# A change to a kernel

A Trainium2 kernel in raw Bass. Each change is traced through the code before it is run; then its result is given, and at the end why.

## The inputs

The reference program's inputs, by name, type and shape:

~~~text
L0_attn_hidden_states: float32 [1, 1024, 256]
L0_attn_q_proj_w: float32 [3072, 256]
L0_attn_kv_a_proj_w: float32 [128, 256]
L0_attn_kv_a_ln_w: float32 [64]
L0_attn_kv_b_proj_w: float32 [4096, 64]
L0_attn_o_proj_w: float32 [256, 2048]
L0_ffn_router_weight: float32 [64, 256]
L0_ffn_gate_up_proj: float32 [64, 256, 192]
L0_ffn_down_proj: float32 [64, 96, 256]
L1_attn_w_f: float32 [256, 256]
L1_attn_w_i: float32 [256, 256]
L1_attn_w_v: float32 [256, 256]
L1_attn_w_q: float32 [256, 256]
L1_attn_w_ro: float32 [256, 256]
L1_attn_w_aux: float32 [256, 256]
L1_attn_w_up: float32 [256, 256]
L1_attn_w_gate: float32 [256, 256]
L1_attn_w_down: float32 [256, 256]
L1_attn_init_state: float32 [256]
L1_ffn_router_w: float32 [256, 8]
L1_ffn_w1: float32 [8, 256, 1024]
L1_ffn_w2: float32 [8, 512, 256]
L1_ffn_w_gate: float32 [256, 1024]
L1_ffn_w_up: float32 [256, 1024]
L1_ffn_w_down: float32 [1024, 256]
~~~

## The kernel

This version passes the check below. Parts that the changes do not touch are left out, as marked.

~~~python
import concourse.bass as bass
from concourse import mybir
from contextlib import ExitStack
P = 128
T, HID = 1024, 256
TILES = T // P
HC = HID // P
HEADS, NOPE, ROPE, VDIM, RANK = 16, 128, 64, 128, 64
QDIM = NOPE + ROPE
PAIRS = HEADS // 2
LN_EPS, RMS_EPS = 1e-5, 1e-6
BANK = 512
MASKED = -1e30
E0, TOP0, CAP, I0 = 64, 8, 128, 96
SLOTS = E0 * CAP
ROW = HID + 2 * TOP0
E1, TOP1, I1, SH = 8, 2, 512, 1024
QUAD = 4
SETS = HEADS // QUAD
GROUPS = TILES * SETS
# ... lines 21 to 23 left out
BLOCKS = T * TOP1 // P + E1 - 1
ROWS_ZEROED = SLOTS // T
EARLY = TOP0 // 2
KEY = T * E0
IN_ADVANCE = 16
IDLE_START = 10
ZEROINGS = ROWS_ZEROED + -(-BLOCKS * P // (T // 2))
def build(nc, x, xT, wq, wq_ropeT, wkv_aT, kv_ln, wkv_b, woT, router0T, gate_up0, down0, w_in, init_state,
# ... lines 32 to 36 left out
    with ctx:
        def sb(name, shape, dt=f32):
            return ctx.enter_context(nc.sbuf_tensor(name, shape, dt))
        def sem(name):
            return ctx.enter_context(nc.semaphore(name))
        def carve(area):
            at = [0]
            def cut(*dims):
# ... lines 45 to 51 left out
                elif len(dims) == 3:
# ... lines 53 to 55 left out
        area1 = sb("area1", [P, HEADS * T])
        area2 = sb("area2", [P, 4 * HC * T])
        area3 = sb("area3", [P, 8192])
        area4 = sb("area4", [P, 6144])
        cutA2, cutA3, cutB4 = carve(area2), carve(area3), carve(area4)
        cutB3, cutC2, cutC3, cutD3, cutD4 = (carve(a) for a in (area3, area2, area3, area3, area4))
        ident = sb("ident", [P, P])
        ident_bf = sb("ident_bf", [P, P], bf16)
# ... lines 64 to 68 left out
        xT_in = cutA2(HC, T)
        sq = cutA2(TILES, RANK)
        keys = cutA2(TILES, P)
        xT_hi = sb("xT_hi", [P, HC, T], f32r)
        xT_lo = sb("xT_lo", [P, HC, T], f32r)
        wkv_a = cutA3(HC, P)
        lnw = sb("lnw", [P, RANK])
        wkb = cutA3(HEADS, RANK)
        wq_h = cutA3(2, HID)
        wv_h = cutA3(2, 2, RANK)
        wo_h = cutA3(2, HID)
        weff = cutA3(2, HC, P)
        weff_hi = sb("weff_hi", [P, 2, HC, P], f32r)
# ... lines 82 to 87 stand in the diff
        q_his = [q_hi[:]] + [weff_hi[:, u] for u in range(2)]
        q_los = [q_lo[:]] + [weff_lo[:, u] for u in range(2)]
# ... lines 90 to 92 left out
        kT_hi = sb("kT_hi", [P, T], f32r)
        kT_lo = sb("kT_lo", [P, T], f32r)
        neg_max = sb("neg_max", [P, 4])
# ... lines 96 to 102 stand in the diff
        stats = sb("stats", [P, 6])
        mv = sb("mv", [P, TILES, 2])
# ... lines 105 to 111 left out
        zero_rows = area4[:, 6144 - T:]
# ... lines 113 to 146 left out
        first_gu = cutC1(IN_ADVANCE * HC * 2 * I0).rearrange("p (e c n) -> p e c n", e=IN_ADVANCE, c=HC)
        first_dn = cutC1(IN_ADVANCE, HID)[0:I0]
# ... lines 149 to 166 left out
        cutE3 = carve(area3[:, TILES * HID + HC * T:])
        xd = carve(area3[:, TILES * HID:TILES * HID + HC * T])(2, HID)
# ... lines 169 to 172 left out
        iota_b = sb("iota_b", [P, BLOCKS])
# ... lines 174 to 188 left out
        own_cmp = sb("own_cmp", [P, BLOCKS, E1])
        owner = sb("owner", [P, BLOCKS])
        owner_i = sb("owner_i", [P, BLOCKS], i32)
        sl1 = sb("sl1", [P, TILES, TOP1])
        slot1 = sb("slot1", [P, TILES, TOP1], i32)
        weight1 = sb("weight1", [P, TILES, TOP1])
# ... lines 195 to 201 stand in the diff
        pT = [ctx.enter_context(nc.psum_tensor(f"probsT_ps{u}", [P, BANK], f32)) for u in range(2)]
        misc = ctx.enter_context(nc.psum_tensor("misc_ps", [P, BANK], f32))
        acc = ctx.enter_context(nc.psum_tensor("acc_ps", [P, BANK], f32))
        ctx_ps = misc
        def out_of(n):
            return seat_of("out", n)[:, 0:HID]
# ... lines 208 to 216 stand in the diff
            sem(n) for n in ("q_half", "q_split", "scores_ready", "max_ready", "probs_ready"))
        pT_ps, hi_done, lo_done, ctx_step, ctx_copied, rinv_done, out_ready, out_read = (
            sem(n) for n in ("pT_ps", "hi_done", "lo_done", "ctx_step", "ctx_copied", "rinv_done", "out_ready",
                             "out_read"))
        dve_w, dve_ln = sem("dve_w"), sem("dve_ln")
# ... lines 222 to 229 stand in the diff
        sent = [sem(f"sent0_{u}") for u in range(2)]
        last_sends = sem("last_sends")
        consts0, route_step, exp_ready, exp_done, winv_done = (
            sem(n) for n in ("consts0", "route_step", "exp_ready", "exp_done", "winv_done"))
        ld_gu = [sem(f"ld_gu{u}") for u in range(RING // 2)]
        ld_xe = [sem(f"ld_xe{u}") for u in range(RING // 2)]
        moved = [sem(f"moved{u}") for u in range(RING)]
        sent_last = moved[0:TOP0]
        ld_even_row = sem("ld_even_row")
        xeT_ps, xeT_done, gu_ready, silu_done, h_done, ye_ps, ye_done = (
            sem(n) for n in ("xeT_ps", "xeT_done", "gu_ready", "silu_done", "h_done", "ye_ps", "ye_done"))
        (ld_wc, combined, comb_step, x2_done, x2T_psd, x2T_done, fi_ready, vq_ready,
         ug_ready, gates_done, mid_step, z_done, r_done, lu_done, mix_ready, mix_read, x3_done) = (
            sem(n) for n in ("ld_wc", "combined", "comb_step", "x2_done", "x2T_psd",
                             "x2T_done", "fi_ready", "vq_ready", "ug_ready", "gates_done", "mid_step", "z_done",
                             "r_done", "lu_done", "mix_ready", "mix_read", "x3_done"))
        gath = [sem(f"gath{u}") for u in range(2)]
        gath_early = [sem(f"gath_early{u}") for u in range(2)]
        ld_first = sem("ld_first")
        early_summed, sum_step = sem("early_summed"), sem("sum_step")
        (ld_w1, ld_sh, ld_router1, x3T_ps, x3T_done, lg1_ready, d_step, ch1_done, pl1_ready, slots1_ready,
         sent1, tanh1, consts1, gs_ready, gs_silu, hs_done, sh_ready, sh_read, last_go) = (
            sem(n) for n in ("ld_w1", "ld_sh", "ld_router1", "x3T_ps", "x3T_done", "lg1_ready", "d_step",
                             "ch1_done", "pl1_ready", "slots1_ready", "sent1", "tanh1", "consts1", "gs_ready",
                             "gs_silu", "hs_done", "sh_ready", "sh_read", "last_go"))
        ld_w2 = [sem(f"ld_w2_{u}") for u in range(2)]
        ld_xd = [sem(f"ld_xd{u}") for u in range(2)]
        st_yd = [sem(f"st_yd{u}") for u in range(2)]
        (xdT_ps, xdT_half, xdT_done, w1_half, w1_split, w1_used, sgd_done, hd_done, hdT_ps, hdT_done, yd_ps, yd_done,
         final_step, result_done) = (
            sem(n) for n in ("xdT_ps", "xdT_half", "xdT_done", "w1_half", "w1_split", "w1_used", "sgd_done", "hd_done", "hdT_ps", "hdT_done", "yd_ps",
                             "yd_done", "final_step", "result_done"))
        st_out = [sem(f"st_out{u}") for u in range(2)]
        rec_ps = [[half[0], half[1], half[2]], [half[3], pT[0], pT[1]]]
        passed = sem("passed")
        root_done = sem("root_done")
        shw_half, shw_split, x3T_half, x3T_split = (sem(n) for n in ("shw_half", "shw_split", "x3T_half", "x3T_split"))
# ... lines 267 to 282 left out
        def await_weights(eng, e):
            if e < IN_ADVANCE:
                eng.wait_ge(ld_first, 8 * IN_ADVANCE)
            else:
                eng.wait_ge(ld_gu[e % RING // 2], 2 * turn(e - IN_ADVANCE, e % RING))
# ... lines 288 to 297 left out
        def blocks_two(eng, body):
            body(0, 0)
            body(1, 1)
            with eng.Fori(1, BLOCKS // 2) as i:
                for u in range(2):
                    body(2 * i + u, u)
            body(BLOCKS - 1, 0)
        def w1_chunk(eng, i):
            e = eng.value_load(owner_i[0:1, bass.ds(i, 1)], min_val=0, max_val=E1 - 1)
            return [w1_s[:, bass.ds(e * (HC * 2 * I1) + (c * 2 * I1 + part * I1), I1)]
# ... lines 308 to 317 left out
        def tile_of(G):
            return G // SETS
        def blocks_to(G):
            q, g = divmod(G, SETS)
            return SETS * q * (q + 1) // 2 + g * (q + 1)
        def steps_at(G, place):
            if not 0 <= G < GROUPS:
# ... lines 325 to 328 left out
            return [blocks_to(G) + k for k in steps_at(G, place) if k <= tile_of(G)]
        route_places = {(2, 6): "rows", (3, 0): "logits", (3, 4): "place"}
# ... lines 331 to 337 stand in the diff
        for G in range(GROUPS + 1):
            for spot in range(8):
# ... lines 340 to 345 stand in the diff
        tenants += [(what, TILES - 1) for what in route_places.values()]
        def seat(what, n):
            return tenants.index((what, n))
        LENT = pT + [acc, half[3]] + half[0:3]
        long_rows = seat("block", blocks_to(SHORT // QUAD - 2))
        tail = seat("block", blocks_to(GROUPS - 1))
        def seats_in_turn():
            seats, at = [], 0
            for k in range(len(tenants)):
                banks_now = 4 if k < long_rows else 3 if k < tail else 7
                at = at % banks_now
                seats.append(at)
# ... lines 358 to 360 left out
        def seat_of(what, n):
            return LENT[seats[seat(what, n)]]
# ... lines 363 to 389 left out
        def head_slots(body):
            for G in range(GROUPS + 2):
                for i in range(QUAD):
                    body(G, i, QUAD * G + i)
        @block.sync
        def _(sp):
            sp.dma_start(xT_in[:], xT.rearrange("(c p) t -> p c t", p=P)).then_inc(ld_xT, 16)
            sp.dma_start(wkv_a[:], wkv_aT.rearrange("(c p) n -> p c n", p=P)).then_inc(ld_kv, 16)
            sp.dma_start(wkb[:], wkv_b.rearrange("(h a p) r -> a p h r", a=2, p=P)[0]).then_inc(ld_head[0], 16)
            sp.dma_start(lnw[:], bass.AP(kv_ln.tensor, 0, [[0, P], [1, RANK]])).then_inc(ld_head[1], 16)
# ... lines 400 to 403 left out
            def load_head(h, u):
                sp.dma_start(wq_h[:, u, :], wq_v[0:P, h, :]).then_inc(ld_head[u], 16)
                sp.dma_start(weff[:, u, :, RANK:], wr_v[:, :, h, :]).then_inc(ld_head[u], 16)
                sp.dma_start(wv_h[:, u], wv_v[:, h, :].unsqueeze(1).broadcast_to([P, 2, RANK])).then_inc(ld_head[u], 16)
# ... lines 408 to 411 left out
            with sp.Fori(1, PAIRS) as j:
                for u in range(2):
                    sp.wait_ge(wvo_ps, 2 * j - 1 + u)
                    sp.wait_ge(weff_split, 2 * j - 1 + u)
                    for dst, src in ((wq_h[:, u, :], wq_v[0:P, bass.ds(2 * j + u, 1), :]),
                                     (weff[:, u, :, RANK:], wr_v[:, :, bass.ds(2 * j + u, 1), :]),
                                     (wv_h[:, u], wv_v[:, bass.ds(2 * j + u, 1), :].broadcast_to([P, 2, RANK])),
                                     (wo_h[:, u, :], wo_v[:, bass.ds(2 * j + u, 1), :])):
                        sp.dma_start(dst, src).then_inc(ld_head[u], 16)
            sp.dma_start(router0[:], router0T.rearrange("(c p) e -> p c e", p=P)).then_inc(ld_x, 16)
            sp.wait_ge(consts0, 1)
# ... lines 423 to 459 stand in the diff
                    sp.wait_ge(ye_ps, e + 2 - RING)
                sp.dma_start(gu_w[:, u:u + 2], gate_up0[:, bass.ds(e, 2)]).then_inc(ld_gu[u // 2], 16)
                sp.dma_start(dn_w[:, u:u + 2, :], down0[:, bass.ds(e, 2), :]).then_inc(ld_gu[u // 2], 16)
            def load_rows(e, u):
                if past(e, RING):
                    sp.wait_ge(xeT_ps, e + 2 - RING)
                    sp.wait_ge(home_done, e + 2 - RING)
# ... lines 467 to 474 stand in the diff
            sp.dma_start(router1_s[:], router1.rearrange("(c p) e -> p c e", p=P)).then_inc(ld_router1, 16)
# ... lines 476 to 478 left out
            sp.wait_ge(pT_ps, blocks_to(GROUPS))
# ... lines 480 to 486 left out
            for e in range(RING, IN_ADVANCE + RING, 2):
                load_rows(e, e % RING)
                if e < 2 * RING:
                    load_weights(IN_ADVANCE + e - RING, e % RING)
            with sp.Fori(1 + IN_ADVANCE // RING, E0 // RING) as i:
# ... lines 492 to 494 left out
            homes_v = ye_d[SLOTS:, :].rearrange("(t p k) n -> t p (k n)", p=P, k=TOP0)
# ... lines 496 to 528 left out
            def load_block(i, u):
                if past(i, 2):
                    sp.wait_ge(xdT_ps, i - 1)
                sp.dma_start(xd[:, u, :], xd_v[:, bass.ds(i, 1), :]).then_inc(ld_xd[u], 16)
# ... lines 533 to 535 left out
            def load_w2(i, u):
                sp.sem_inc(passed, 1)
                e = sp.value_load(owner_i[0:1, bass.ds(i, 1)], min_val=0, max_val=E1 - 1)
                if past(i, 2):
                    sp.wait_ge(yd_ps, i - 1)
                sp.dma_start(w2_b[:, u:u + 1], w2[:, bass.ds(e, 1)]).then_inc(ld_w2[u], 16)
            def load_step(i, u):
                if before(i, BLOCKS - 1):
# ... lines 544 to 550 left out
            with sp.Fori(1, BLOCKS // 2) as i:
                for u in range(2):
                    load_step(2 * i + u, u)
            load_step(BLOCKS - 1, 0)
# ... lines 555 to 560 left out
        def _(pool):
            pool.memset(ident[:], 0.0).then_inc(made, 1)
            pool.memset(causal[:], 0.0).then_inc(made, 1)
            pool.memset(minus_half[:], -0.5).then_inc(made, 1)
            pool.wait_ge(made, 3)
            pool.affine_select(out=ident[:], in_=ident[:], compare_op=ALU.not_equal, fill=1.0, base=0,
                               pattern=[[-1, P]], channel_multiplier=1).then_inc(made, 1)
# ... lines 568 to 579 stand in the diff
                      allow_small_or_imprecise_dtypes=True).then_inc(consts0, 1)
            pool.wait_ge(consts0, 3)
            pool.tensor_scalar(by_expert, iota_e[:], 1.0 - KEY, float(E0 * KEY), ALU.mult, ALU.add).then_inc(consts0, 1)
            pool.iota(iota_b[:], pattern=[[1, BLOCKS]], base=0, channel_multiplier=0,
                      allow_small_or_imprecise_dtypes=True).then_inc(consts1, 1)
            pool.iota(iota_r[:], pattern=[[P, TILES]], base=0, channel_multiplier=0,
                      allow_small_or_imprecise_dtypes=True).then_inc(consts1, 1)
# ... lines 587 to 595 stand in the diff
            pool.tensor_tensor(rms[:], ms[:], minus_half[:], ALU.pow).then_inc(dve_step, 1)
            def split_q(m):
                qt, h = divmod(2 * m, HEADS)
                two = qT[:, h * T:(h + 2) * T].rearrange("p (h t) -> p h t", h=2)[:, :, qt * P:(qt + 1) * P]
# ... lines 600 to 603 left out
                pool.tensor_tensor(q_los[m % 3], two, q_his[m % 3].bitcast(f32), ALU.subtract).then_inc(q_split, 1)
            def rstd_of(k, s=0):
                pool.wait_ge(var_done, k + 1)
# ... lines 607 to 613 stand in the diff
                pool.wait_ge(exp_done, t + 1)
                pool.indirect_dma_start(xe_d, bass.IndirectOffsetOnAxis(send_i[:, t, k:k + 1], 0), x1_rows[:, t, :],
# ... lines 616 to 621 left out
            def pool_slot(G, i, n):
                if n % 2 == 0 and n // 2 + 3 < TILES * PAIRS:
                    split_q(n // 2 + 3)
                if i == 1:
                    for g in outs_at(G):
# ... lines 627 to 633 stand in the diff
                if SETS + 2 <= G < GROUPS and (G % SETS, i) == (2, 0):
                    rstd_of(tile_of(G) - 1)
# ... lines 636 to 640 left out
            def send_home(e, u):
                hold(pool, ye_done, e + 1)
                hold(pool, home_done, e + 2 - u % 2)
                pool.indirect_dma_start(ye_d, bass.IndirectOffsetOnAxis(home_i[:, u:u + 1], 0),
                                        ye[:, u, :], None).then_inc(moved[u], 16)
            pool.wait_ge(zeroed, 16 * ZEROINGS)
# ... lines 647 to 677 left out
            pool.wait_ge(st_yd[0], 16 * (BLOCKS - BLOCKS // 2))
            pool.wait_ge(st_yd[1], 16 * (BLOCKS // 2))
            for t in range(TILES):
                for k in range(TOP1):
                    pool.indirect_dma_start(last_rows[:, t, k, :], None, yd_d,
                                            bass.IndirectOffsetOnAxis(slot1[:, t, k:k + 1], 0)).then_inc(moved[t], 16)
# ... lines 684 to 686 left out
        def _(act):
# ... lines 688 to 690 left out
            def weff_copy(h, u):
                act.wait_ge(weff_ps, h + 1)
                act.copy(weff[:, u, :, 0:RANK],
                         pT[u][:, 0:HC * RANK].rearrange("p (c r) -> p c r", c=HC)).then_inc(weff_f32, 1)
            def q_copy(h, u):
                hold(act, qT_ps, h + 1)
                act.activation(qT[:, bass.ds(h * T, T)], banks[u][:], ACT.Copy,
# ... lines 698 to 701 left out
            with act.Fori(1, PAIRS) as j:
# ... lines 703 to 707 left out
            def exp_probs(n):
# ... lines 709 to 712 left out
                if row_before(n) >= 0:
                    act.wait_ge(pT_ps, blocks_to(row_before(n) // QUAD + 1))
                if n >= 3 * QUAD:
                    act.wait_ge(rinv_done, n // QUAD - 2)
                s, k = stat_of(n)
                act.activation(row_of(n)[:, 0:L], score_bank(n)[:, 0:L], ACT.Exp, bias=neg_max[:, n % 4:n % 4 + 1],
                               accum_out=rsum[:, s, k:k + 1]).then_inc(probs_ready, 1)
            def copy_hi(b):
                act.wait_ge(pT_ps, b + 1)
                if b >= 3:
                    act.wait_ge(ctx_step, b - 2)
                act.activation(pT_hi[b % 3], seat_of("block", b)[:], ACT.Copy).then_inc(hi_done, 1)
# ... lines 725 to 730 stand in the diff
                    act.wait_ge(logits_done, t)
                act.copy(x1T[:], seat_of("rows", t)[:, 0:HID].rearrange("p (c n) -> p c n", c=HC)).then_inc(x1T_done, 1)
            def exp_choices(t):
                act.wait_ge(exp_ready, t + 1)
                act.activation(exps[:, t, :], top_v[:, t, 1:], ACT.Exp, accum_out=wsum[:, t:t + 1]).then_inc(exp_done, 1)
            for n in range(AHEAD):
                exp_probs(n)
            def act_slot(G, i, n):
                for place in (2 * i, 2 * i + 1):
                    if route_at(G, place) == "rows":
# ... lines 741 to 746 stand in the diff
                    exp_probs(m)
                if SETS + 2 <= G < GROUPS and (G % SETS, i) == (3, 3):
# ... lines 749 to 756 left out
            def expert_out(e, u):
# ... lines 758 to 760 left out
                act.wait_ge(home_done, e + 2 - u % 2)
# ... lines 762 to 767 left out
            def copy_x2T(t, u):
                act.wait_ge(x2T_psd, t + 1)
                act.copy(x2T[:, u], x1T_ps_c).then_inc(x2T_done, 1)
                hold(act, x2_done, t + 1)
                act.activation(x1_flat[:, bass.ds(t * ROW, HID)], x2[:, u, :], ACT.Copy).then_inc(x2T_done, 1)
# ... lines 773 to 796 left out
            def round_weights(n):
# ... lines 798 to 800 left out
                for m, w in enumerate((sh_g, sh_u)):
                    act.copy(shw_hi[:, n % 2, m], w[:, :, k * P:(k + 1) * P]).then_inc(shw_half, 1)
# ... lines 803 to 808 left out
            for c in range(HC):
                act.wait_ge(x3T_ps, c + 1)
                act.copy(x3T[:, c, 0:BANK], half[2 * c]).then_inc(x3T_done, 1)
# ... lines 812 to 814 left out
            act.copy(x3T[:, 0, BANK:], half[1]).then_inc(x3T_done, 1)
# ... lines 816 to 834 left out
            def block_T(i, u):
# ... lines 836 to 838 left out
                act.copy(xdT_hi[:, u], x1T_ps_c).then_inc(xdT_half, 1)
            def round_w1(i, chunks, js):
                for j in js:
                    if past(i, 1):
                        act.wait_ge(w1_used, CHUNKS * (i - 1) + j + 1)
                    act.copy(w1_hi[j], chunks[j]).then_inc(w1_half, 1)
            def block_out(i, u):
# ... lines 846 to 848 left out
                act.copy(yd[:, u, :], acc[:, 0:HID]).then_inc(yd_done, 1)
                act.wait_ge(yd_done, i + 1)
                act.dma_start(yd_v[:, bass.ds(i, 1), :], yd[:, u, :]).then_inc(st_yd[u], 16)
# ... lines 852 to 863 left out
            def block_steps(i, u):
                ahead = before(i, BLOCKS - 2)
# ... lines 866 to 870 left out
                if before(i, BLOCKS - 1):
# ... lines 872 to 874 left out
                if not before(i, BLOCKS - 2):
                    if before(i, BLOCKS - 1):
                        act.wait_ge(w1_used, CHUNKS * BLOCKS)
                    round_weights(SC + i - (BLOCKS - 2))
# ... lines 879 to 881 left out
            with act.Fori(1, BLOCKS // 2 - 1) as i:
                for u in range(2):
                    block_steps(2 * i + u, u)
            for i in range(BLOCKS - 3, BLOCKS):
# ... lines 886 to 892 stand in the diff
        @block.vector
        def _(dve):
            dve.wait_ge(ld_xT, 16)
# ... lines 896 to 907 left out
            def wvo_copy(m):
                hold(dve, wvo_ps, 2 * m + 2)
                for b in range(2):
                    ins = dve.tensor_copy(wvo[b * RANK:(b + 1) * RANK, bass.ds(m * HID, HID)],
                                          misc[b * RANK:(b + 1) * RANK, b * HID:(b + 1) * HID])
# ... lines 913 to 917 left out
            dve.tensor_scalar(ms[:], ms[:], 1.0 / RANK, RMS_EPS, ALU.mult, ALU.add).then_inc(dve_step, 1)
            split_weff(0, 0, 0)
            split_weff(1, 1, 0)
            dve.tensor_copy(keys[:, :, RANK:], kv_ps[:, :, RANK:]).then_inc(keys_done, 1)
            dve.wait_ge(dve_step, 3)
            dve.wait_ge(ld_head[1], 16 + 64)
            for t in range(TILES):
                dve.scalar_tensor_tensor(keys[:, t, 0:RANK], kv_ps[:, t, 0:RANK], rms[:, t:t + 1], lnw[:],
# ... lines 926 to 938 left out
            with dve.Fori(2, PAIRS) as j:
# ... lines 940 to 946 left out
            def copy_lo(b):
                dve.wait_ge(pT_ps, b + 1)
                dve.wait_ge(hi_done, b + 1)
                dve.tensor_tensor(pT_lo[b % 3], seat_of("block", b)[:], pT_hi[b % 3].bitcast(f32),
# ... lines 951 to 959 stand in the diff
                    dve.wait_ge(out_ready, g - 2)
                for b, other in ((0, 1), (1, 0)):
                    mine_, its = (slice(k * RANK, (k + 1) * RANK) for k in (b, other))
# ... lines 963 to 966 left out
            def add_out(g):
                t, first = g // SETS, g % SETS == 0
# ... lines 969 to 987 left out
            def attention_variance(t):
                dve.wait_ge(out_read, (t + 1) * SETS)
# ... lines 990 to 992 left out
            def read_logits(t):
                dve.wait_ge(logits_done, t + 1)
                dve.tensor_copy(logits, seat_of("logits", t)[:, 0:E0]).then_inc(logits_read, 1)
# ... lines 996 to 1020 left out
            def assign(t):
# ... lines 1022 to 1024 left out
                dve.tensor_tensor(place, seat_of("place", t)[:, 0:E0], by_expert, ALU.add).then_inc(place_read, 1)
# ... lines 1026 to 1042 left out
            dve.tensor_copy(latent[:, :, 0:RANK], keys[:, :, 0:RANK]).then_inc(keys_done, 1)
# ... lines 1044 to 1098 left out
            dve.reciprocal(wsum[:], wsum[:]).then_inc(winv_done, 1)
# ... lines 1100 to 1109 left out
            def find_mine(e, u):
# ... lines 1111 to 1113 left out
                if past(e, 2):
                    dve.wait_ge(home_done, e)
                shape = [P, 2, TOP0]
                for a, test in enumerate((ALU.is_equal, ALU.is_lt)):
                    dve.tensor_tensor(mine[:, a], xe[:, u:u + 2, HID:HID + TOP0],
                                      iota_e[:, bass.ds(e, 2)].unsqueeze(2).broadcast_to(shape), test).then_inc(home_step, 2)
                dve.wait_ge(home_step, 5 * e + 2)
                dve.tensor_tensor(mine[:, 0, :, 1:], mine[:, 0, :, 1:], xe[:, u:u + 2, HID + TOP0 + 1:],
                                  ALU.mult).then_inc(home_step, 2)
            def find_home(e, u):
                dve.wait_ge(home_step, 5 * e + 6)
# ... lines 1125 to 1127 left out
                dve.tensor_reduce(hw[:, :, u:u + 2], mine, AX.X, ALU.add).then_inc(home_step, 2)
                dve.wait_ge(home_step, 5 * e + 8)
                dve.tensor_tensor(hw[:, 1, u:u + 2], hw[:, 1, u:u + 2], xe[:, u:u + 2, HID + TOP0],
# ... lines 1131 to 1137 stand in the diff
            find_home(0, 0)
            gated(0, 0)
            for e in range(E0):
# ... lines 1141 to 1146 left out
                elif e % 2 and e + 1 < E0:
                    find_home(e + 1, (e + 1) % RING)
            def combine(t, u):
# ... lines 1150 to 1161 left out
                dve.scalar_tensor_tensor(y_odd, y_even, wsum[:, bass.ds(t, 1)], x1_flat[:, bass.ds(t * ROW, HID)],
# ... lines 1163 to 1165 left out
            def combine_first():
                dve.wait_ge(ld_first, 8 * IN_ADVANCE + 16)
# ... lines 1168 to 1202 left out
            def add_mix(t, u):
# ... lines 1204 to 1207 left out
                dve.tensor_tensor(y[:], acc[:, 0:HID], x1_flat[:, bass.ds(t * ROW, HID)], ALU.add).then_inc(mix_read, 1)
# ... lines 1209 to 1250 left out
            dve.tensor_copy(x3T[:, 1, BANK:], half[3]).then_inc(x3T_done, 1)
            split_x3(0)
# ... lines 1253 to 1259 stand in the diff
            link(ins)
            for t in range(TILES):
# ... lines 1262 to 1266 left out
            for k in range(TOP1):
                link(dve.tensor_tensor(oh1[:, :, k, :], iota_e[:, 0:E1].unsqueeze(1).broadcast_to(sh4),
                                       tf1[:, :, k:k + 1].broadcast_to(sh4), ALU.is_equal))
# ... lines 1270 to 1280 left out
            link(dve.tensor_tensor(blk_cmp[:], pl1[:, TILES, :].unsqueeze(2).broadcast_to(sh5),
                                   iota_r[:].unsqueeze(1).broadcast_to(sh5), ALU.is_gt))
# ... lines 1283 to 1288 left out
            link(dve.tensor_tensor(pl1[:, 0:TILES, :], pl1[:, 0:TILES, :],
                                   blk_start[:].unsqueeze(1).broadcast_to(sh4), ALU.add))
# ... lines 1291 to 1381 left out
            def last_norm(t):
                if t >= TILES // 2:
                    dve.wait_ge(root_done, t + 1 - TILES // 2)
                    dve.reciprocal(rstd[:, t:t + 1], root[:, t:t + 1]).then_inc(rstd_done, 1)
# ... lines 1386 to 1393 left out
            dve.wait_ge(yd_ps, BLOCKS)
            for c in range(SC):
                if c == SC - 1:
                    for u in range(2):
                        dve.wait_ge(st_yd[u], 16 * (BLOCKS // 2 + (1 - u) * (BLOCKS % 2)))
# ... lines 1399 to 1407 left out
            for t in range(TILES // 2, TILES):
# ... lines 1409 to 1412 left out
                elif t == TILES // 2 + 1:
# ... lines 1414 to 1419 left out
        def _(pe):
# ... lines 1421 to 1423 left out
                pe.matmul(out_ap, lh, rl, start=False, stop=False)
                return pe.matmul(out_ap, ll, rh, start=False, stop=stop)
# ... lines 1426 to 1432 stand in the diff
            for t in range(TILES):
                for c in range(HC):
# ... lines 1435 to 1437 left out
            def absorb(h, u, i):
# ... lines 1439 to 1441 left out
                for c in range(HC):
                    last = pe.matmul(pT[u][:, c * RANK:(c + 1) * RANK], wq_h[:, u, c * P:(c + 1) * P],
                                     wkb[:, bass.ds(h, 1), :], start=True, stop=True)
# ... lines 1445 to 1482 left out
            pe.wait_ge(wvo_done, PAIRS)
            def scores(n):
                bank = score_bank(n)
                pe.wait_ge(q_split, n // 2 + 1)
                if heads_before(n) > 0:
                    pe.wait_ge(probs_ready, heads_before(n))
                if n == SHORT + 1:
                    await_read(*max((tenants[j] for j in range(long_rows) if seats[j] == 3), key=tenants.index))
                q = q_his[n // 2 % 3][:, n % 2, :], q_los[n // 2 % 3][:, n % 2, :]
                L = (n // HEADS + 1) * P
                for b in range(0, L, BANK):
# ... lines 1494 to 1496 left out
                    if diag:
                        last = pe.matmul(bank[:, L - P:L], ident_bf[:], causal[:], start=False, stop=True)
                last.then_inc(scores_ready, 1)
            def take_seat(what, n):
                at = seat_before(what, n)
                if at is None:
                    return
                await_read(*tenants[at])
            def await_read(before_it, k):
                if before_it == "out":
                    pe.wait_ge(out_read, k + 1)
                elif before_it == "block":
                    pe.wait_ge(hi_done, k + 1)
                    pe.wait_ge(lo_done, k + 1)
                elif before_it == "rows":
# ... lines 1512 to 1517 stand in the diff
                b = blocks_to(G) + k
                pe.wait_ge(probs_ready, QUAD * (G + 1))
                take_seat("block", b)
                for i in range(QUAD):
                    last = pe.transpose(seat_of("block", b)[:, i * P:(i + 1) * P],
                                        row_of(QUAD * G + i)[:, k * P:(k + 1) * P], ident[:])
                last.then_inc(pT_ps, 1)
            def context(G, k):
# ... lines 1526 to 1531 left out
                        pe.wait_ge(keys_done, TILES + 3)
# ... lines 1533 to 1538 stand in the diff
                m = g % SETS * 2
                for a in range(2):
# ... lines 1541 to 1543 left out
            def transpose_x1(t):
                pe.wait_ge(x1_done, t + 1)
                take_seat("rows", t)
                for c in range(HC):
                    last = pe.transpose(seat_of("rows", t)[:, c * P:(c + 1) * P], x1[:, t, c * P:(c + 1) * P], ident[:])
                last.then_inc(x1T_psd, 1)
            def route(t):
                pe.wait_ge(ld_x, 32)
                pe.wait_ge(x1T_done, t + 1)
                take_seat("logits", t)
                for c in range(HC):
                    last = pe.matmul(seat_of("logits", t)[:, 0:E0], x1T[:, c, :], router0[:, c, :], start=c == 0, stop=c == HC - 1)
                last.then_inc(logits_done, 1)
            def count_places(t):
                pe.wait_ge(chosen_done, t + 1)
                take_seat("place", t)
                place_ps = seat_of("place", t)[:, 0:E0]
# ... lines 1561 to 1566 left out
            def steps(G, place):
# ... lines 1568 to 1570 left out
                elif what == "logits":
                    route(tile_of(G) - 1)
                elif what == "place":
# ... lines 1574 to 1579 left out
            def pe_slot(G, i, n):
                steps(G, 2 * i)
# ... lines 1582 to 1587 stand in the diff
            head_slots(pe_slot)
            run_idle(8)
# ... lines 1590 to 1600 left out
            def transpose_rows(e, u):
# ... lines 1602 to 1607 left out
                for c in range(HC):
                    last = pe.transpose(pT[u % 2][:, c * P:(c + 1) * P], xe[:, u, c * P:(c + 1) * P], ident[:])
# ... lines 1610 to 1802 left out
            pe.wait_ge(hd_done, BLOCKS)
# ... lines 1804 to 1847 left out
~~~

## The check

Each version is built for the chip and then run in the instruction-level simulator with its race detector on. The run must end, and the outputs must be finite and agree with the reference within bounds. A version can fail by a data race, a semaphore race, a deadlock, NaN or inf, wrong values, a read of memory that it has not written, or a refusal by the build. The simulator fills memory that was never written with NaN and refuses most reads of bytes that still belong to an earlier tile.

## Change 1, to the kernel above

~~~diff
--- before.py
+++ after.py
@@ -82,6 +82,7 @@
         weff_lo = sb("weff_lo", [P, 2, HC, P], f32r)
         wvo = cutA3(PAIRS * HID)
         ctxS, shares = cutA3(3, HID), cutA3(3, HID)
+        rinv = cutA3(2, QUAD, RANK)
         qT = area1
         q_hi = sb("q_hi", [P, 2, P], f32r)
         q_lo = sb("q_lo", [P, 2, P], f32r)
@@ -96,7 +97,6 @@
         pT_hi = [xT_hi[:, 0, 0:BANK], xT_hi[:, 0, BANK:], xT_lo[:, 1, 0:BANK]]
         pT_lo = [xT_lo[:, 0, 0:BANK], xT_lo[:, 0, BANK:], xT_lo[:, 1, BANK:]]
         rsum = sb("rsum", [P, 3, QUAD])
-        rinv = sb("rinv", [P, 3, QUAD])
         y = sb("y", [P, HID])
         sgd = sb("sgd", [P, 2, BANK])
         ctxT = sgd[:, 0, :]
@@ -195,7 +195,6 @@
         result = area1[:, TILES * TOP1 * HID:TILES * (TOP1 + 1) * HID].rearrange("p (t n) -> p t n", t=TILES)
         xd_d = nc.dram_tensor("xd_d", (BLOCKS * P, HID), f32).ap()
         yd_d = nc.dram_tensor("yd_d", (BLOCKS * P, HID), f32).ap()
-        shares_d = nc.dram_tensor("shares_d", (GROUPS, QUAD // 2, 2, P), f32).ap()
         xe_d = nc.dram_tensor("xe_d", (KEY, ROW), f32).ap()
         ye_d = nc.dram_tensor("ye_d", (SLOTS + T * TOP0, HID), f32).ap()
         banks = [ctx.enter_context(nc.psum_tensor(f"scores{u}", [P, 2 * BANK], f32)) for u in range(2)]
@@ -208,9 +207,10 @@
         half = [banks[u][:, b * BANK:(b + 1) * BANK] for u in range(2) for b in range(2)]
         ld_x, ld_xT, ld_kv = (sem(n) for n in ("ld_x", "ld_xT", "ld_kv"))
         ld_head = [sem(f"ld_head{u}") for u in range(2)]
-        consts, made = sem("consts"), sem("made")
+        made = sem("made")
         x_split, kv_ready, keys_done, kT_ps, k_split, ctx_summed, ctx_shared = (
             sem(n) for n in ("x_split", "kv_ready", "keys_done", "kT_ps", "k_split", "ctx_summed", "ctx_shared"))
+        shares_ps, shares_done = sem("shares_ps"), sem("shares_done")
         weff_ps, weff_f32, weff_split, wvo_ps, wvo_done, qT_ps, qT_done = (
             sem(n) for n in ("weff_ps", "weff_f32", "weff_split", "wvo_ps", "wvo_done", "qT_ps", "qT_done"))
         q_half, q_split, scores_ready, max_ready, probs_ready = (
@@ -222,8 +222,7 @@
         dve_step, var_done, rstd_done, x1_done = (
             sem(n) for n in ("dve_step", "var_done", "rstd_done", "x1_done"))
         block = ctx.enter_context(nc.Block())
-        rows_zeroed, homes_made, home_step, home_done = (
-            sem(n) for n in ("rows_zeroed", "homes_made", "home_step", "home_done"))
+        rows_zeroed, home_step, home_done = (sem(n) for n in ("rows_zeroed", "home_step", "home_done"))
         zeroed, x1T_psd, x1T_done, logits_done, logits_read, chosen_done, place_done, place_read, send_done = (
             sem(n) for n in ("zeroed", "x1T_psd", "x1T_done", "logits_done", "logits_read", "chosen_done",
                              "place_done", "place_read", "send_done"))
@@ -331,7 +330,7 @@
         def route_at(G, place):
             return route_places.get((G % SETS, place)) if SETS + 2 <= G < GROUPS else None
         def out_slot(g):
-            return g + (2 if g >= 2 else 3)
+            return g + 2
         def outs_at(G):
             return [g for g in range(GROUPS) if out_slot(g) == G]
         tenants = []
@@ -340,6 +339,8 @@
                 if route_at(G, spot):
                     tenants.append((route_at(G, spot), tile_of(G) - 1))
                 tenants += [("block", b) for b in blocks_at(G - 1, spot)]
+                if spot == 3 and 0 <= G - 1 < GROUPS:
+                    tenants.append(("shares", G - 1))
                 if spot == 5:
                     tenants += [("out", g) for g in outs_at(G)]
         tenants += [("out", g) for g in outs_at(GROUPS + 1)]
@@ -423,37 +424,13 @@
             for b in range(SLOTS // T):
                 sp.dma_start(xe_d[b * T:(b + 1) * T, :].rearrange("(p b a) n -> p b (a n)", p=P, b=4),
                              zero_rows[:, 0:2 * ROW].unsqueeze(1).broadcast_to([P, 4, 2 * ROW])).then_inc(rows_zeroed, 16)
-            def zero(j):
-                b = j + SLOTS // T
-                if b < 2 * SLOTS // T:
-                    sp.dma_start(ye_d[b * T:(b + 1) * T, :].rearrange("(p b a) n -> p b (a n)", p=P, b=2),
-                                 zero_rows[:].unsqueeze(1).broadcast_to([P, 2, T])).then_inc(zeroed, 16)
-                    return
-                b = (j - SLOTS // T) * T // 2
+            for b in range(SLOTS // T, 2 * SLOTS // T):
+                sp.dma_start(ye_d[b * T:(b + 1) * T, :].rearrange("(p b a) n -> p b (a n)", p=P, b=2),
+                             zero_rows[:].unsqueeze(1).broadcast_to([P, 2, T])).then_inc(zeroed, 16)
+            for b in range(0, BLOCKS * P, T // 2):
                 n = min(T // 2, BLOCKS * P - b)
                 sp.dma_start(xd_d[b:b + n, :].rearrange("(p a) n -> p (a n)", p=P),
                              zero_rows[:, 0:n * HID // P]).then_inc(zeroed, 16)
-            def spread_shares(g):
-                sp.wait_ge(rinv_done, g + 1)
-                sp.dma_start(shares_d[g].rearrange("a b p -> p (a b)"), rinv[:, g % 3, :],
-                             allow_slow_non_contiguous=True).then_inc(ld_kv, 16)
-                if g >= 3:
-                    sp.wait_ge(ctx_shared, g - 2)
-                sp.wait_ge(ld_kv, 16 * (g + 2))
-                for b in range(2):
-                    sp.dma_start(shares[b * RANK:(b + 1) * RANK, g % 3, :].rearrange("p (a n) -> p a n", a=2),
-                                 bass.AP(shares_d.tensor, (g * QUAD + b) * P, [[0, RANK], [2 * P, 2], [1, P]])).then_inc(ld_xT, 16)
-            def load_first(e):
-                sp.dma_start(first_gu[:, e:e + 4], gate_up0[:, e:e + 4]).then_inc(ld_first, 16)
-                sp.dma_start(first_dn[:, e:e + 4, :], down0[:, e:e + 4, :]).then_inc(ld_first, 16)
-            for g in range(GROUPS):
-                spread_shares(g)
-                if 0 <= g - 2 * SETS < ZEROINGS:
-                    zero(g - 2 * SETS)
-                if g == GROUPS - 2:
-                    sp.wait_ge(q_split, TILES * PAIRS)
-                    load_first(0)
-                    load_first(4)
             xe_v = xe_d[0:SLOTS, :].rearrange("(p e) n -> p e n", p=P)
             def load_weights(e, u):
                 if past(e, IN_ADVANCE + RING):
@@ -467,8 +444,10 @@
                 sp.dma_start(xe[:, u:u + 2, :], xe_v[:, bass.ds(e, 2), :]).then_inc(ld_xe[u // 2], 16)
             sp.wait_ge(rows_zeroed, 16 * ROWS_ZEROED)
             sp.wait_ge(zeroed, 16 * ZEROINGS)
-            for e in range(8, IN_ADVANCE, 4):
-                load_first(e)
+            sp.wait_ge(q_split, TILES * PAIRS)
+            for e in range(0, IN_ADVANCE, 4):
+                sp.dma_start(first_gu[:, e:e + 4], gate_up0[:, e:e + 4]).then_inc(ld_first, 16)
+                sp.dma_start(first_dn[:, e:e + 4, :], down0[:, e:e + 4, :]).then_inc(ld_first, 16)
             sp.dma_start(w_c, w_in).then_inc(ld_wc, 16)
             sp.dma_start(wo_c, w_mix).then_inc(ld_wc, 16)
             sp.dma_start(init2[:], init_state).then_inc(ld_router1, 16)
@@ -568,12 +547,12 @@
             pool.affine_select(out=causal[:], in_=causal[:], compare_op=ALU.is_ge, fill=MASKED, base=0,
                                pattern=[[-1, P]], channel_multiplier=1).then_inc(made, 1)
             pool.wait_ge(made, 5)
-            pool.tensor_copy(ident_bf[:], ident[:]).then_inc(consts, 1)
+            pool.tensor_copy(ident_bf[:], ident[:]).then_inc(made, 1)
             pool.memset(zero_rows[:], 0.0).then_inc(consts0, 1)
             pool.memset(ones_bf[:], float(E0)).then_inc(made, 1)
             pool.memset(earlier[:], float(E0)).then_inc(made, 1)
             pool.memset(chosen_before[:, 0, :], 0.0).then_inc(made, 1)
-            pool.wait_ge(made, 8)
+            pool.wait_ge(made, 9)
             pool.affine_select(out=earlier[:], in_=earlier[:], compare_op=ALU.is_gt, fill=0.0, base=0,
                                pattern=[[1, P]], channel_multiplier=-1).then_inc(consts0, 1)
             pool.iota(iota_e[:], pattern=[[1, E0]], base=0, channel_multiplier=0,
@@ -587,9 +566,9 @@
             pool.memset(ones_e[:], 1.0).then_inc(consts1, 1)
             pool.memset(last_eps[:], LN_EPS).then_inc(consts1, 1)
             pool.iota(first_home, pattern=[[P * TOP0, TILES]], base=SLOTS, channel_multiplier=TOP0,
-                      allow_small_or_imprecise_dtypes=True).then_inc(homes_made, 1)
+                      allow_small_or_imprecise_dtypes=True).then_inc(consts1, 1)
             pool.iota(no_home, pattern=[[1, E0]], base=0, channel_multiplier=E0,
-                      allow_small_or_imprecise_dtypes=True).then_inc(homes_made, 1)
+                      allow_small_or_imprecise_dtypes=True).then_inc(consts1, 1)
             pool.memset(cb1[:, 0, :], 0.0).then_inc(consts1, 1)
             pool.memset(tally[:], 0.0).then_inc(consts1, 1)
             pool.wait_ge(dve_step, 2)
@@ -607,7 +586,7 @@
                 pool.tensor_tensor(rstd[:, s:s + 1], mv[:, s, 1:2], minus_half[:, 0:1], ALU.pow).then_inc(rstd_done, 1)
             def share(g):
                 pool.wait_ge(ctx_summed, 2 * g + 2)
-                pool.wait_ge(ld_xT, 16 + 32 * (g + 1))
+                pool.wait_ge(shares_done, g + 1)
                 pool.tensor_tensor(ctxS[:, g % 3, :], ctxS[:, g % 3, :], shares[:, g % 3, :], ALU.mult).then_inc(ctx_shared, 1)
             def send(t, k):
                 pool.wait_ge(send_done, t + 1)
@@ -627,7 +606,7 @@
                         share(g)
                 t, at = divmod(n - 2 * HEADS, HEADS)
                 if t == 0 and at == 0:
-                    pool.wait_ge(homes_made, 2)
+                    pool.wait_ge(consts1, 6)
                     pool.wait_ge(rows_zeroed, 16 * ROWS_ZEROED)
                 if 0 <= t < TILES - 1 and (t < TILES - 2 and at % 2 or t == TILES - 2 and at < TOP0):
                     send(t, at // 2 if t < TILES - 2 else at)
@@ -725,6 +704,11 @@
             def copy_ctx(G):
                 act.wait_ge(ctx_step, blocks_to(G + 1))
                 act.copy(ctxT, ctx_ps[:]).then_inc(ctx_copied, 1)
+            def copy_shares(g):
+                act.wait_ge(shares_ps, g + 1)
+                if g >= 3:
+                    act.wait_ge(ctx_shared, g - 2)
+                act.copy(shares[:, g % 3, :], seat_of("shares", g)[:, 0:HID]).then_inc(shares_done, 1)
             def copy_x1T(t):
                 act.wait_ge(x1T_psd, t + 1)
                 if t:
@@ -741,6 +725,8 @@
                         copy_x1T(tile_of(G) - 1)
                     for b in blocks_at(G - 1, place):
                         copy_hi(b)
+                if i == 2 and 0 <= G - 1 < GROUPS:
+                    copy_shares(G - 1)
                 if i == QUAD - 1 and 0 <= G - 1 < GROUPS:
                     copy_ctx(G - 1)
                 for m in heads_at(n):
@@ -886,7 +872,7 @@
                 block_steps(i, i % 2)
             act.wait_ge(hd_done, BLOCKS)
             shared_act(1)
-            act.wait_ge(consts1, 6)
+            act.wait_ge(consts1, 8)
             for t in range(TILES // 2, TILES):
                 act.wait_ge(dve_ln, 2 * (3 * TILES + t) + 2)
                 act.activation(root[:, t:t + 1], mv[:, t, 1:2], ACT.Sqrt, bias=last_eps[:]).then_inc(root_done, 1)
@@ -951,9 +937,9 @@
                                   ALU.subtract).then_inc(lo_done, 1)
             def invert(G):
                 dve.wait_ge(probs_ready, QUAD * (G + 1))
-                if G >= 3:
-                    dve.wait_ge(ld_kv, 16 * (G - 1))
-                dve.reciprocal(rinv[:, G % 3, :], rsum[:, G % 3, :]).then_inc(rinv_done, 1)
+                if G >= 2:
+                    dve.wait_ge(shares_ps, G - 1)
+                dve.reciprocal(rinv[:, G % 2], rsum[:, G % 3, :].unsqueeze(2).broadcast_to([P, QUAD, RANK])).then_inc(rinv_done, 1)
             def sum_context(g):
                 dve.wait_ge(ctx_copied, g + 1)
                 if g >= 3:
@@ -1131,7 +1117,7 @@
                                   ALU.add).then_inc(home_step, 2)
                 dve.wait_ge(home_step, 5 * e + 10)
                 dve.tensor_tensor(home_i[:, u:u + 2], hw[:, 1, u:u + 2], no_home[:, bass.ds(e, 2)], ALU.max).then_inc(home_done, 2)
-            dve.wait_ge(homes_made, 2)
+            dve.wait_ge(consts1, 6)
             copy_xeT(0, 0)
             copy_xeT(1, 1)
             find_mine(0, 0)
@@ -1253,7 +1239,7 @@
             split_weights(1)
             link = chain(dve, d_step)
             dve.wait_ge(lg1_ready, 1)
-            dve.wait_ge(consts1, 6)
+            dve.wait_ge(consts1, 8)
             link(dve.tensor_copy(lg1[:], misc[:, 0:TILES * E1].rearrange("p (t e) -> p t e", t=TILES)))
             for t in range(TILES):
                 ins = dve.max(tv1[:, t, :], lg1[:, t, :])
@@ -1426,7 +1412,7 @@
             def run_idle(n, bank=misc):
                 for _ in range(n):
                     pe.matmul(bank[:, 0:P], ident[:], ident[:], start=True, stop=True)
-            pe.wait_ge(consts, 1)
+            pe.wait_ge(made, 6)
             run_idle(IDLE_START)
             pe.wait_ge(ld_xT, 16)
             pe.wait_ge(ld_kv, 16)
@@ -1512,6 +1498,8 @@
                     pe.wait_ge(x1T_done, k + 1)
                 elif before_it == "logits":
                     pe.wait_ge(logits_read, k + 1)
+                elif before_it == "shares":
+                    pe.wait_ge(shares_done, k + 1)
                 else:
                     pe.wait_ge(place_read, k + 1)
             def transpose_probs(G, k):
@@ -1533,6 +1521,13 @@
                 pe.matmul(ctx_ps[:], latent[:, k, :], pT_hi[b % 3], start=k == 0, stop=False)
                 pe.wait_ge(lo_done, b + 1)
                 pe.matmul(ctx_ps[:], latent[:, k, :], pT_lo[b % 3], start=False, stop=k == tile_of(G)).then_inc(ctx_step, 1)
+            def spread_shares(g):
+                pe.wait_ge(rinv_done, g + 1)
+                take_seat("shares", g)
+                for a in range(2):
+                    last = pe.transpose(seat_of("shares", g)[:, a * P:(a + 1) * P],
+                                        rinv[:, g % 2, 2 * a:2 * a + 2].rearrange("p b r -> p (b r)"), ident[:])
+                last.then_inc(shares_ps, 1)
             def output(g):
                 pe.wait_ge(ctx_shared, g + 1)
                 take_seat("out", g)
@@ -1582,6 +1577,8 @@
                 for m in heads_at(n):
                     scores(m)
                 steps(G, 2 * i + 1)
+                if i == 1 and 0 <= G - 1 < GROUPS:
+                    spread_shares(G - 1)
                 if i == 2:
                     for g in outs_at(G):
                         output(g)
~~~

### Trace

1. The diff, hunk by hunk.
- `rinv` moves from its own `[P,3,QUAD]` tensor to `cutA3(2, QUAD, RANK)` in area3.
- `shares_d` goes from DRAM. `consts` goes, and its increment joins `made`. `shares_ps` and `shares_done` are new. `homes_made` joins `consts1`.
- `out_slot` becomes `g + 2` for every g.
- `tenants` gains `("shares", G - 1)` after the block of spot 3.
- SP: `spread_shares` goes with its `ld_kv` and `ld_xT` increments. The zeroings and first weight loads become plain loops.
- Pool: `made` waits 9, `share` waits `shares_done`, homes wait `consts1` 6.
- ACT: new `copy_shares` at `i == 2`; its `consts1` wait is now 8.
- DVE: `invert` writes a broadcast reciprocal and waits `shares_ps`; waits move to `consts1` 6 and 8.
- PE: first wait `made` 6, a "shares" case in `await_read`, and `spread_shares` at `i == 1`.

2. Does area3 hold `rinv`? The printed A3 cuts are 256 + 1024 + 512 + 256 + 512 + 512 + 2048 + 768 + 768 = 6656 floats. The new 2·4·64 = 512 floats give 7168 of 8192. `cut` has a three-dim branch. The extents of the overlaying C3 and D3 cuts are left out, so nothing is concluded about them.

3. Can `pe.wait_ge(made, 6)` pass before `ident_bf` is written? Three memsets and two selects give 5, and Pool itself waits for 5. The next increment of `made` is the copy's. The three memsets behind it make 9, in the one Pool FIFO queue, and Pool then waits 9. The count is the copy's turn, as `consts0` 1 is for `zero_rows`.

4. `consts1`: iota_b 1, iota_r 2, ones_e 3, last_eps 4, first_home 5, no_home 6, cb1 7, tally 8. Waits of 6 cover both homes and waits of 8 cover everything. This closes.

5. Is `rinv` overwritten early? `invert(2)` writes slot 0 and waits `shares_ps` 1, the completion of the transposes of g = 0. G = 31 writes slot 1 and waits 30, which is g = 29. The `rsum` row is still guarded by ACT's `rinv_done` wait. Each transpose input `rinv[:, g % 2, 2a:2a+2]` is [128,128], and the output takes 256 columns of one bank. For a = 0, partitions 0-63 receive head 0 and 64-127 head 1, the layout the DMA with `b * RANK` gave. The values are right.

6. `shares` slots: `copy_shares(g)` from g = 3 waits `ctx_shared` g - 2, so slot g % 3 has been multiplied. Pool's `share(g)` waits `shares_done` g + 1. This closes.

7. SP: first loads now wait `zeroed` and `q_split` 128. `ld_first` still receives 8 DMAs of 16 = 128 = 8·IN_ADVANCE. The number of zeroings is unchanged.

8. Seats need the order of tenants against the order of ACT. In slot G PE does `steps(G,3)`, then `spread_shares(G - 1)`, so the tenant list matches PE at spot 3. Outputs at spot 5 match `i == 2` as well. The seat count is 4 before `long_rows`, 3 until `tail`, then 7. SHORT is left out, but rows longer than one bank begin at n = 64, and `half[3]` is given up at `n == SHORT + 1`. So the late tiles run on three seats up to slot 31, and `tail` begins with group 31's blocks in slot 32.

9. An ordinary late slot, group of tile 7, with one block per place (the body of `steps_at` is left out; eight blocks over eight places is the natural reading): b0 b1 b2 b3 S b4 b5 O b6 b7. With three seats, S follows b1, b4 follows b2, b5 follows b3, and O follows S. O needs `shares_done`. ACT at `i == 2` does copy_hi(b4), copy_hi(b5), then `copy_shares`, and PE issued b4, b5 and S before O. This slot proceeds.

10. A slot with a route entry at place 4: `route_places` has (3, 4): "place", so G % 4 = 3, for instance G = 31 with group 30 of tile 7. At spot 4 the route entry is appended before the block. The order is b2 b3 S place b4 b5. With three seats, `place` takes b2's seat, b4 takes b3's, and b5 takes the seat of S.

11. What does b5 then wait for? `take_seat("block", b)` calls `await_read("shares", 30)`, which is `pe.wait_ge(shares_done, k + 1)`. The sole increment of that value is in `copy_shares(30)`. ACT's program in that slot is
`for b in blocks_at(G - 1, place): copy_hi(b)` for places 4 and 5, and only after that loop `if i == 2 ...: copy_shares(G - 1)`.
`copy_hi(b5)` begins with `act.wait_ge(pT_ps, b + 1)`, and that count comes from the transposes of b5, which PE has not issued.

12. Can another order break the cycle? The Trainium skill's PSUM page calls the ScalarE queue strict FIFO, and its architecture page gives each engine its own instruction stream, so ACT cannot reach `copy_shares` past the wait. PE likewise stands at b5. No other line increments `shares_done`. If `steps_at` puts more than one block in a place, the cycle only needs two blocks in places 4 and 5 together. With a lag of two steps spread evenly (ten over eight places), place 4 holds k = 5 and 6 and place 5 holds k = 7, and the result is the same. Only a layout leaving fewer than two blocks there in every such late slot would escape.

13. Early slots: with four seats the order S place O leaves the seat of S alone, so nothing stops there. The first hang would be in a later slot with G % 4 = 3, once three seats apply.

14. Remaining place: `out_slot` g + 2 puts output 0 in slot 2 at `i == 2`, with `share` at `i == 1` and the context copied in slot 1. The last output falls in slot 33, which `head_slots` covers.

15. Weighing: data, counts and layout close. The seat cycle of steps 10-11 does not depend on timing. PE waits for `shares_done` while ACT, ahead of that copy, waits for `pT_ps` of the very block PE holds back. The hidden `steps_at` and `SHORT` leave some doubt. The forecast is a deadlock.

Verdict before the run: it deadlocks (chance of passing: 17 in 100).

### Result

The version deadlocked.

~~~text
DeadlockException: Deadlock detected!
simulate(): machine quiescent with 19 timeline(s) still parked — deadlock:
  Core 0: ACT waits for PE, PE waits for ACT.
  The program has branches, so an instruction said to be still to come may never run.
  Core 0: ACT is stuck at I-2620 (EventSemaphore, just before kernel.py:703): pT_ps (Sem127) is 77 and must be >= 78. PE I-9327 (Matmult, kernel.py:1510) would add 1, but comes 3 instructions after I-9324, where PE is stuck; 66 more instructions would add to it.
  Core 0: PE is stuck at I-9324 (Matmult, kernel.py:1510): shares_done (Sem114) 
~~~

## Trying a fix

Steps 10-11 found this cycle: in slot 23 ACT waits at `pT_ps` 78 in `copy_hi(77)`, while PE, before block 77's transposes, waits for `shares_done`, which only the later `copy_shares(22)` can raise. ACT needs PE's tenant order, shares before places 4 and 5.

~~~diff
--- before.py
+++ after.py
@@ -721,4 +721,6 @@
                 exp_probs(n)
             def act_slot(G, i, n):
+                if i == 2 and 0 <= G - 1 < GROUPS:
+                    copy_shares(G - 1)
                 for place in (2 * i, 2 * i + 1):
                     if route_at(G, place) == "rows":
@@ -726,6 +728,4 @@
                     for b in blocks_at(G - 1, place):
                         copy_hi(b)
-                if i == 2 and 0 <= G - 1 < GROUPS:
-                    copy_shares(G - 1)
                 if i == QUAD - 1 and 0 <= G - 1 < GROUPS:
                     copy_ctx(G - 1)
~~~

`copy_shares` now needs only the transposes PE issues before places 4 and 5 and the product from three groups earlier. Any later `copy_hi` in those places already needed PE past that point, so the move should add no cycle. No count or space changes. The left-out DVE slot order, area overlays and the phases after slot 23 may still hide a fault, but the first 22 groups ran without a reported race. Chance of passing: 80 in 100.

The patched version passed the check.

The run confirms the cure: the cycle is gone and no fault behind it shows; the patched version was not run on a chip. The diff only moves `copy_shares(G - 1)`, so the on-chip spreading stays whole. It gives up `copy_hi` of places 4 and 5 running ahead of that copy. Before PE issues such blocks it has issued the shares transposes, and in `output` of an earlier slot it has waited for a higher `ctx_shared` count than the copy needs, so the copy's own waits hold nothing back that PE did not.

## Why change 1 failed

The rule comes from the code: when tenants share seats in turn, each engine that frees a seat has to do so before it waits for the tenant that takes that seat next. PE's seat order and ACT's program order contradicted each other there. Before the change the shares went through DRAM and held no seat, so no block waited for such a copy. These are plain semaphore waits, so a chip would hang too (not run).

The trace in hindsight. Steps 10 and 11 decided it: the route tenant shifts the seats, so the last block of the group inherits the shares seat while ACT's copy stands behind that block. Slot 23 is of the pattern G % 4 = 3 that step 13 named; slot 19, of the same pattern, was passed, and why rests on the left-out lines.

Step 7 is false in "`q_split` 128": `TILES * PAIRS` is 8 · 8 = 64. Step 12's "k = 5 and 6" is for place 4 of a group of tile 7, with ten steps. Group 22 is of tile 5, so the same spread gives it eight steps, one per place, with k = 4 and 5 in places 4 and 5.

Steps 9, 12 and 13 rested on the left-out `steps_at` and `SHORT`. The failing run fits two blocks after S in slot 23 and three seats, though those lines stay unprinted. The patched version passed, so data, counts and layout closed as step 15 said.

To carry over. When a change adds a tenant to PSUM banks shared in turn, find who takes its seat next in every slot pattern, including the one where a route entry shifts the order. Then check that the reader's engine frees the seat before it waits for that next tenant.
